# A change to a kernel

A Trainium2 kernel in raw Bass. Each change is traced through the code before it is run; then its result is given, and at the end why.

## The inputs

From the reference program:

~~~python
kernel_name = 'mk_adaln_ffn_d1_seqx_r4_1088e7'
~~~

The reference program's inputs, by name, type and shape:

~~~text
x: float32 [64, 64, 512]
itok_B_0_7: int32 [64]
L0_cond_weights: float32 [8, 64, 64]
L0_ffn_gate_w: float32 [8, 512]
L0_ffn_expert_fc1: float32 [8, 352, 512]
L0_ffn_expert_fc2: float32 [8, 352, 512]
L0_ffn_expert_proj: float32 [8, 512, 352]
L0_ffn_shared_fc1: float32 [1408, 512]
L0_ffn_shared_fc2: float32 [1408, 512]
L0_ffn_shared_proj: float32 [512, 1408]
L0_ffn_shared_gate_w: float32 [1, 512]
~~~

## The kernel

This version passes the check below. Parts that the changes do not touch are left out, as marked.

~~~python
from contextlib import ExitStack
import concourse.bass as bass
from concourse import mybir
ALU = mybir.AluOpType
ACT = mybir.ActivationFunctionType
AX_X = mybir.AxisListType.X
F32 = mybir.dt.float32
F32R = mybir.dt.float32r
BF16 = mybir.dt.bfloat16
I32 = mybir.dt.int32
U32 = mybir.dt.uint32
P = 128
BATCH, CIN, C = 64, 64, 512
DOUT = 64
# ... lines 15 to 23 stand in the diff
FCH = [(0, 128), (128, 128), (256, 96)]
FS = 1408
SCH = FS // P
PARTS = [list(range(0, 5)), list(range(5, 11))]
REGION = [[0, 1, 2, 3, 4], [3, 4, 5, 0, 1, 2]]
EARLY = [2, 3]
BT = 4
BLOCKS = TILES // BT
BN = BT * P
TS = 256
# ... lines 34 to 40 stand in the diff
_at = 0
for _name, _n in (("ident", P), ("before", P), ("rev", E * TILES), ("col", P), ("pidx", 1),
                  ("choice_tile", CHOICES), ("thr", THR), ("xtile", XT)):
    CONST[_name] = (_at, _n)
    _at += _n
NCONST = _at
def build_program(nc, x, subj, cond_w, gates, ew12, ewp, sw12, swp, consts, out):
    xf_dram = nc.dram_tensor("xf_rows", (TOKENS, C), F32, kind="Internal").ap()
    xt_dram = nc.dram_tensor("xf_transposed", (TILES, P, C), F32, kind="Internal").ap()
# ... lines 50 to 54 left out
    with ctx:
        def sb(name, shape, dt):
            return ctx.enter_context(nc.sbuf_tensor(name, shape, dt))
        def sem(name):
            return ctx.enter_context(nc.semaphore(name))
        cst = sb("cst", [P, NCONST], F32)
        gate_w = sb("gate_w", [P, KC, E + 1], F32)
        subj_sb = sb("subj_sb", [1, BATCH], I32)
        before_bf = sb("before_bf", [P, P], BF16)
        ones_bf = sb("ones_bf", [P, P], BF16)
        col_bf = sb("col_bf", [P, P], BF16)
        ctile_bf = sb("ctile_bf", [P, CHOICES], BF16)
# ... lines 67 to 77 left out
        x_hi = sb("x_hi", [P, KC, BN], F32R)
        x_lo = sb("x_lo", [P, KC, BN], F32R)
# ... lines 80 to 91 left out
        xt = sb("xt", [P, 2, KC, P], F32)
        xt_in = sb("xt_in", [P, BT, C], F32)
        free_at = [0]
        def temp(*shape, dt=F32, parts=P):
            n = 1
            for d in shape:
                n *= d
            words = n if dt != BF16 else n // 2
            a = raw12[0:parts, free_at[0]:free_at[0] + words]
            free_at[0] += words
            assert free_at[0] <= 5632
            a = a if dt == F32 else a.bitcast(dt)
            names = "abc"[:len(shape)]
            return a if len(shape) == 1 else a.rearrange(
                f"p ({' '.join(names)}) -> p {' '.join(names)}", **dict(zip(names, shape)))
        top1, top2, tmp, rest, total, scan = (temp(E, TILES) for _ in range(6))
        both_bf = temp(E, TILES, dt=BF16)
        small = temp(8, TILES)
        cmp_thr = temp(E, THR)
        percnt = temp(8, E)
        cmp_tile = temp(XT, E - 1, parts=1)
        te_f = temp(XT, parts=1)
        posf = temp(CHOICES)
        hi_i = temp(CHOICES, dt=I32)
# ... lines 116 to 126 stand in the diff
        ident = const("ident")
# ... lines 128 to 137 stand in the diff
        frow_stored = [sem(f"frow_stored{i}") for i in range(4)]
        ft_done = sem("ft_done")
        fxt_stored = [sem(f"fxt_stored{i}") for i in range(2)]
        fxt_ready = sem("fxt_ready")
        routed = sem("routed")
        logits_kept = sem("logits_kept")
# ... lines 144 to 148 left out
        ranks_done = sem("ranks_done")
        ranks_kept = sem("ranks_kept")
        ids_ready = sem("ids_ready")
        ids_used = sem("ids_used")
        routing_done = sem("routing_done")
        class Ffn:
            def __init__(self, n):
# ... lines 156 to 158 left out
                self.rows_loaded = [sem(f"{n}_rows{i}") for i in range(2)]
                self.t_done = sem(f"{n}_t_done")
                self.x_hi = sem(f"{n}_x_hi")
                self.x_lo = sem(f"{n}_x_lo")
# ... lines 163 to 168 left out
                self.o_kept = sem(f"{n}_o_kept")
        shared = [Ffn("s0"), Ffn("s1")]
# ... lines 171 to 178 left out
        def at_least(eng, s, value):
            if not isinstance(value, int) or value > 0:
                eng.wait_ge(s, value)
        def all_xf_stored(eng):
            for u in range(4):
                eng.wait_ge(frow_stored[u], 16 * (TILES // 4))
# ... lines 185 to 203 left out
        def _(sp):
            def front_load(t, u):
                sp.dma_start(x_tiles[:, u, :], x_rows[bass.ds(t * P, P), :]).then_inc(fx_loaded[u], 16)
            def front_store(t, u):
                sp.wait_ge(frow_ready, t + 1)
                sp.dma_start(xf_dram[bass.ds(t * P, P), :], rows[:, u, :]).then_inc(frow_stored[u], 16)
            def front_store_xt(t, u):
# ... lines 211 to 218 stand in the diff
                front_store(t, k % 4)
            sp.dma_start(subj_sb[:, :], subj).then_inc(maps_in, 16)
# ... lines 221 to 228 stand in the diff
                f, ch = shared[n], PARTS[n][q]
                sp.dma_start(raw12[:, (q % 5) * 1024:(q % 5 + 1) * 1024], sw12[ch]).then_inc(f.raw_loaded[q], 16)
                sp.dma_start(rawp[:, q * 512:(q + 1) * 512], swp[ch]).then_inc(f.raw_loaded[q], 16)
            def load_xt(n, b):
                sp.dma_start(xt_in[:, :, :], xt_dram[bass.ds(b * BT, BT), :, :].rearrange("r p n -> p r n")
                             ).then_inc(shared[n].rows_loaded[0], 16)
# ... lines 235 to 237 left out
            def store_res(n, b):
                sp.wait_ge(row_summed[n], BT * (b + 1))
                sp.dma_start((part_dram, out_rows)[n][bass.ds(b * BN, BN), :].rearrange("(r p) c -> p r c", p=P),
                             res[:, :, :]).then_inc(res_stored[n], 16)
            def shared_step(n, b):
                sp.wait_ge(shared[n].x_lo, b + 1)
                load_xt(n, b + 1)
# ... lines 245 to 255 stand in the diff
                store_res(0, b)
# ... lines 257 to 285 stand in the diff
                sp.dma_start(raw12[:, u * 2816:(u + 1) * 2816], ew12[bass.ds(e, 1), :, :].rearrange("e p n -> (e p) n")
                             ).then_inc(ex.raw_loaded[u], 16)
                w = ewp[bass.ds(e, 1), :, :].rearrange("e f c -> (e f) c")
                sp.dma_start(rawp[:, u * 1536:u * 1536 + 1024].rearrange("p (k c) -> p k c", k=2),
                             w[0:256, :].rearrange("(k p) c -> p k c", p=P)).then_inc(ex.raw_loaded[u], 16)
                sp.dma_start(rawp[0:96, u * 1536 + 1024:(u + 1) * 1536], w[256:F, :]).then_inc(ex.raw_loaded[u], 16)
            sp.wait_ge(routing_done, 1)
# ... lines 293 to 299 stand in the diff
                sp.dma_start(slot_dram[bass.ds(i * TS, TS), :].rearrange("(r p) c -> p r c", p=P),
                             res[:, 2 * u:2 * u + 2, :]).then_inc(y_stored[u], 16)
# ... lines 302 to 305 left out
            with sp.Fori(0, (XT - 3) // 2) as it:
# ... lines 307 to 314 left out
            sp.wait_ge(shared[1].w_lo, 1)
            load_raw(1, 5)
            store_y(XT - 1, 0)
            sp.wait_ge(res_stored[0], 16 * BLOCKS)
# ... lines 319 to 323 left out
            sp.wait_ge(res_stored[1], 16 * BLOCKS)
        @block.gpsimd
        def _(pool):
# ... lines 327 to 343 left out
            def gather_rows(i, u):
# ... lines 345 to 347 left out
                for r in range(2):
                    s = 2 * u + r
                    pool.indirect_dma_start(rows[:, s, :], None, xf_dram,
                                            bass.IndirectOffsetOnAxis(idx_stage[:, s:s + 1].bitcast(U32), 0),
                                            ).then_inc(ex.rows_loaded[u], 16)
# ... lines 353 to 367 left out
            pool.wait_ge(ex.rows_loaded[0], 32 * ((XT + 1) // 2))
# ... lines 369 to 374 left out
        def _(pe):
            def front_map(t, k, bank, loads):
                pe.wait_ge(fx_loaded[k % 4], 16 * loads)
                pe.wait_ge(map_ready, 2 * (t + 1))
                pe.matmul(bank[:, :], wblk[:, k % 4, :], x_tiles[:, k % 4, :], start=True, stop=True).then_inc(cond_done, 1)
# ... lines 380 to 421 stand in the diff
                for k in ks:
                    m = pe.transpose(bank_t[r % 2][:, k * P:(k + 1) * P], source[:, k * P:(k + 1) * P], ident)
                if KC - 1 in ks:
                    m.then_inc(f.t_done, 1)
            def product(dst, stat, moving, first, last, small=None):
                (sh, sl), (mh, ml) = stat, moving
                for i, (a, m) in enumerate(((sh, mh), (sh, ml), (sl, mh))):
                    mm = pe.matmul(dst, a, m, start=(first and i == 0), stop=(last and i == 2))
# ... lines 430 to 447 stand in the diff
                    for h in range(2):
                        for k in range(KC):
                            a = REGION[n][j] * 1024 + k * 256 + h * P
                            m = product(bank_h[2 * (j % 2) + h][:, :], (w12_hi[:, a:a + P], w12_lo[:, a:a + P]),
                                        (x_hi[:, k, :], x_lo[:, k, :]), k == 0, k == KC - 1)
# ... lines 453 to 466 stand in the diff
                    pe.wait_ge(logits_kept, LEAD + SLOTS * b + 3)
                for j in range(chunks):
                    if r == 0:
                        pe.wait_ge(f.h_lo, b * chunks + j + 1)
                        if isinstance(b, int) and b == 0:
                            pe.wait_ge(f.w_lo, 2 * j + 2)
                    c = slice(r * P, (r + 1) * P)
                    w = slice(REGION[n][j] * 512, (REGION[n][j] + 1) * 512)
                    m = product(bank_o[r % 2][:, :], (h_hi[:, j, c], h_lo[:, j, c]),
                                (wp_hi[:, w], wp_lo[:, w]), j == 0, j == chunks - 1)
                    if j == chunks - 1:
                        m.then_inc(f.o_full, 1)
# ... lines 479 to 525 stand in the diff
            for r in range(BT):
                shared_row(0, BLOCKS - 1, r)
            def expert_stage1(i, u):
                pe.wait_ge(ex.x_lo, 2 * (i + 1))
                pe.wait_ge(ex.w_lo, PIECES * i + KC)
                for j, (f0, fn) in enumerate(FCH):
                    at_least(pe, ex.h_mul, 3 * (i - 1) + j + 1)
# ... lines 533 to 538 left out
            def expert_stage2(i, u, following):
                pe.wait_ge(ex.w_lo, PIECES * (i + 1))
                if isinstance(i, int) and i == 0:
                    pe.wait_ge(shared[0].o_kept, TILES)
# ... lines 543 to 558 left out
            def expert_step(i, it, u):
                expert_stage1(i, u)
                pe.wait_ge(ex.rows_loaded[1 - u], 32 * (it + 1 + u))
# ... lines 562 to 569 left out
            pe.wait_ge(ex.o_kept, 2 * XT)
# ... lines 571 to 574 left out
            for r in range(BT):
                shared_row(1, BLOCKS - 1, r)
        @block.scalar
        def _(act):
            copy = lambda o, i: nc.scalar.activation(o, i, ACT.Copy)
            def front_rows(t, k, bank, stores):
                act.wait_ge(cond_done, t + 1)
                if not (isinstance(stores, int) and stores == 0):
# ... lines 583 to 595 stand in the diff
                act.wait_ge(f.t_done, n + r + 1)
                copy(x_hi[:, :, r * P:(r + 1) * P], bank_t[r % 2][:, :].rearrange("p (k t) -> p k t", k=KC)
                     ).then_inc(f.x_hi, 1)
            def split_shared(n, q):
# ... lines 600 to 606 stand in the diff
                        split_shared(n, j + ahead)
# ... lines 608 to 640 stand in the diff
            def split_w(i, u, part):
                pieces = list(expert_pieces(u))
                for k in part:
                    raw, hi, _ = pieces[k]
                    copy(hi, raw).then_inc(ex.w_hi, 1)
            def w_waits(i, u, loads):
                act.wait_ge(ex.raw_loaded[u], 48 * loads)
                at_least(act, ex.o_full, 2 * (i - 1))
            def keep_y(i, u, it):
                for r in range(2):
# ... lines 651 to 653 left out
                    copy(res[:, 2 * u + r, :], bank_o[r][:, :]).then_inc(ex.o_kept, 1)
            def expert_gate(i, j):
                fn = FCH[j][1]
                act.wait_ge(ex.h_full, 3 * i + j + 1)
                nc.scalar.activation(g_sb[0:fn, j * TS:(j + 1) * TS], bank_h[j][0:fn, 0:TS], ACT.Silu).then_inc(ex.g_ready, 1)
# ... lines 659 to 671 left out
            act.wait_ge(shared[0].o_full, TILES)
            split_w(0, 0, range(KC, PIECES))
            act.wait_ge(res_stored[0], 16 * BLOCKS)
# ... lines 675 to 686 left out
            with act.Fori(1, BLOCKS - 1) as b:
                shared_step(1, b)
            gates(1, BLOCKS - 1)
        @block.vector
        def _(dve):
            steps = [0]
            def link(ins):
# ... lines 694 to 704 stand in the diff
                if not (isinstance(stores, int) and stores == 0):
                    dve.wait_ge(fxt_stored[k % 2], 16 * stores)
                nc.vector.tensor_copy(xt[:, k % 2, :, :], bank[:, :].rearrange("p (k t) -> p k t", k=KC)
                                      ).then_inc(fxt_ready, 1)
            def front_logits(t, bank):
# ... lines 710 to 728 stand in the diff
            def over_e(a):
                return a.rearrange("p e t -> p t e")
            def spread(a):
                return a.unsqueeze(1).to_broadcast([P, E, TILES])
            def flat(a):
                return a.rearrange("p e t -> p (e t)")
# ... lines 735 to 740 left out
            def route_first():
# ... lines 742 to 744 left out
            def route_second():
# ... lines 746 to 748 left out
                nc.vector.tensor_tensor(tmp[:, :, :], lg, spread(small[:, 0, :]), ALU.subtract).then_inc(shifted, 1)
            def route_weights():
                dve.wait_ge(exps, 2)
                link(nc.vector.tensor_reduce(small[:, 3, :], over_e(tmp[:, :, :]), AX_X, ALU.add))
                link(nc.vector.reciprocal(p_top[:, 0, :], small[:, 3, :]))
                link(nc.vector.tensor_tensor(p_top[:, 1, :], p_top[:, 0, :], small[:, 2, :], ALU.mult))
                link(nc.vector.memset(tmp[:, :, :], 0.0))
# ... lines 756 to 763 stand in the diff
                ends = scan[:, :, TILES - 1:TILES].rearrange("p e t -> p (e t)")
                link(nc.vector.tensor_copy(prev[:, 1:E], ends[:, 0:E - 1]))
                link(nc.vector.tensor_tensor(cnt, ends, prev, ALU.subtract))
                link(nc.vector.tensor_tensor(cmp_thr[:, :, :], cnt.unsqueeze(2).to_broadcast([P, E, THR]),
                                             const("thr").unsqueeze(1).to_broadcast([P, E, THR]), ALU.is_gt))
                link(nc.vector.tensor_reduce(tiles, cmp_thr[:, :, :], AX_X, ALU.add))
            def tile_experts():
# ... lines 771 to 779 left out
            def choice_slots():
# ... lines 781 to 783 left out
                for k, mask in enumerate((top1, top2)):
                    link(nc.vector.tensor_tensor(tmp[:, :, :], mask[:, :, :], total[:, :, :], ALU.mult))
                    link(nc.vector.tensor_reduce(posf[:, k * TILES:(k + 1) * TILES], over_e(tmp[:, :, :]), AX_X, ALU.add))
            def slot_places():
                slots = slot_of[:, :, :].rearrange("p k t -> p (k t)")
                link(nc.vector.tensor_copy(slots, posf[:, :]))
                nc.vector.tensor_scalar(hi_i[:, :], slots, 7, None, ALU.logical_shift_right)
                link(nc.vector.tensor_scalar(lo_i[:, :], slots, P - 1, None, ALU.bitwise_and))
# ... lines 792 to 811 stand in the diff
                g = slice(tok * width, (tok + 1) * width)
                dve.wait_ge(f.g_ready, n + 1)
                nc.vector.tensor_tensor(h_sb[0:fn, g], bank2, g_sb[0:fn, g], ALU.mult).then_inc(f.h_mul, 1)
# ... lines 815 to 817 left out
                nc.vector.tensor_tensor(h_lo[0:fn, j, 0:width], h_sb[0:fn, g], h_hi[0:fn, j, 0:width], ALU.subtract
                                        ).then_inc(f.h_lo, 1)
            def rest_x(f, n, r):
                dve.wait_ge(f.x_hi, n + 1)
                c = slice(r * P, (r + 1) * P)
                nc.vector.tensor_tensor(x_lo[:, :, c], bank_t[r % 2][:, :].rearrange("p (k t) -> p k t", k=KC),
                                        x_hi[:, :, c], ALU.subtract).then_inc(f.x_lo, 1)
            def split_shared(n, q):
                for k, (raw, hi, lo) in enumerate(shared_pieces(n, q)):
# ... lines 827 to 846 stand in the diff
            def row_sum(n, b, r):
                f, t = shared[n], b * BT + r
                dve.wait_ge(f.o_full, t + 1)
                nc.vector.scalar_tensor_tensor(out=res[:, r, :], in0=bank_o[r % 2][:, :], scalar=s_gate[:, bass.ds(t, 1)],
                                               in1=res[:, r, :], op0=ALU.mult, op1=ALU.add).then_inc(f.o_kept, 1)
                if n == 0:
                    return
                dve.wait_ge(f.o_kept, t + 1)
                dve.wait_ge(picked_in[r % 2], 32 * (b * 2 + r // 2 + 1))
                for k in range(2):
                    last = nc.vector.scalar_tensor_tensor(out=res[:, r, :], in0=picked[:, r % 2, k, :],
                                                          scalar=p_top[:, k, bass.ds(t, 1)],
                                                          in1=res[:, r, :], op0=ALU.mult, op1=ALU.add)
                    if k == 0:
# ... lines 861 to 898 stand in the diff
                for k in part:
                    raw, hi, lo = pieces[k]
                    dve.wait_ge(ex.w_hi, PIECES * i + k + 1)
                    nc.vector.tensor_tensor(lo, raw, hi, ALU.subtract).then_inc(ex.w_lo, 1)
            def expert_hidden(i, j):
                fn = FCH[j][1]
                hidden(ex, 3 * i + j, j, fn, TS, bank_h[j][0:fn, TS:2 * TS], j)
# ... lines 906 to 914 left out
            dve.wait_ge(res_loaded[0], 16 * BLOCKS)
# ... lines 916 to 932 left out
            dve.wait_ge(res_loaded[1], 16 * BLOCKS)
            for r in range(BT):
                row_sum(1, BLOCKS - 1, r)
def constants():
    import numpy as np
    c = {
# ... lines 939 to 941 left out
        "col": np.tile(np.arange(P), (P, 1)),
        "pidx": np.arange(P)[:, None],
        "choice_tile": np.tile(np.arange(CHOICES) % TILES, (P, 1)),
# ... lines 945 to 948 left out
def kernel(x, itok_B_0_7, L0_cond_weights, L0_ffn_gate_w, L0_ffn_expert_fc1, L0_ffn_expert_fc2, L0_ffn_expert_proj,
# ... lines 950 to 954 left out
    gates = np.concatenate([np.asarray(L0_ffn_gate_w), np.asarray(L0_ffn_shared_gate_w)], axis=0)
# ... lines 956 to 978 left out
~~~

## The check

Each version is built for the chip and then run in the instruction-level simulator with its race detector on. The run must end, and the outputs must be finite and agree with the reference within bounds. A version can fail by a data race, a semaphore race, a deadlock, NaN or inf, wrong values, a read of memory that it has not written, or a refusal by the build. The simulator fills memory that was never written with NaN and refuses most reads of bytes that still belong to an earlier tile.

## Change 1, to the kernel above

~~~diff
--- before.py
+++ after.py
@@ -15,9 +15,10 @@
 NSUB = 8
 TOKENS = BATCH * DOUT
 TILES = TOKENS // P
-LEAD = 8
+LEAD = 4
 SLOTS = 8
-FRONT_BLOCKS = (TILES - LEAD) // SLOTS
+FULL = (TILES - LEAD) // SLOTS
+LAST = (TILES - LEAD) % SLOTS
 KC = C // P
 E = 8
 F = 352
@@ -34,7 +35,7 @@
 XT = 2 * TOKENS // TS + E - 1
 HALVES = 2 * XT
 CHOICES = 2 * TILES
-GRP = 16
+GRP = 8
 THR = TOKENS // TS
 BIG = -3.0e38
 CONST = {}
@@ -116,11 +117,11 @@
         lo_i = temp(CHOICES, dt=I32)
         half_bf = temp(CHOICES, dt=BF16)
         lane_bf = temp(CHOICES, dt=BF16)
-        ids_bf = temp(GRP, 2, HALVES, dt=BF16)
+        ids_bf = [temp(GRP, 2, HALVES, dt=BF16) for _ in range(2)]
         tok_f = temp(HALVES)
         pick_bf = picked[:, :, :, :].rearrange("p a b c -> p (a b c)").bitcast(BF16)
-        is_lane = pick_bf[:, 0:GRP * P].rearrange("p (g n) -> p g n", g=GRP)
-        is_half = pick_bf[:, GRP * P:GRP * (P + HALVES)].rearrange("p (g n) -> p g n", g=GRP)
+        is_lane = pick_bf[:, 0:2 * GRP * P].rearrange("p (u g n) -> p u g n", u=2, g=GRP)
+        is_half = pick_bf[:, 2 * GRP * P:GRP * (2 * P + HALVES)].rearrange("p (g n) -> p g n", g=GRP)
         def const(name, parts=P):
             a, n = CONST[name]
             return cst[0:parts, a:a + n]
@@ -128,10 +129,14 @@
         bank_t = [ctx.enter_context(nc.psum_tensor(f"bank_t{i}", [P, 512], F32)) for i in range(2)]
         bank_o = [ctx.enter_context(nc.psum_tensor(f"bank_o{i}", [P, 512], F32)) for i in range(2)]
         bank_h = [ctx.enter_context(nc.psum_tensor(f"bank_h{i}", [P, 512], F32)) for i in range(4)]
+        lead_bank = bank_t + bank_o
         consts_in = sem("consts_in")
+        ident_in = sem("ident_in")
+        gate_w_in = sem("gate_w_in")
         fx_loaded = [sem(f"fx_loaded{i}") for i in range(4)]
         maps_in = sem("maps_in")
         map_zeroed = sem("map_zeroed")
+        lead_hi = sem("lead_hi")
         map_ready = sem("map_ready")
         cond_done = sem("cond_done")
         frow_ready = sem("frow_ready")
@@ -211,8 +216,13 @@
                 sp.wait_ge(fxt_ready, t + 1)
                 sp.dma_start(xt_dram[bass.ds(t, 1), :, :].rearrange("t p n -> (t p) n"),
                              xt[:, u, :, :].rearrange("p k t -> p (k t)")).then_inc(fxt_stored[u], 16)
-            def front_slot(t, k, load):
-                front_store_xt(t - 1, (k - 1) % 2)
+            def lead_store(t):
+                front_store(t, t)
+                sp.wait_ge(fxt_ready, t + 1)
+                sp.dma_start(xt_dram[t], xt_in[:, t, :]).then_inc(fxt_stored[t % 2], 16)
+            def front_slot(t, k, load, follows=True):
+                if follows:
+                    front_store_xt(t - 1, (k - 1) % 2)
                 if load:
                     sp.wait_ge(cond_done, t + 1)
                     front_load(t + 4, k % 4)
@@ -221,8 +231,7 @@
             for k in range(2):
                 sp.dma_start(maps[64 * k:64 * k + 64, :, :], cond_w.rearrange("s c d -> c s d")).then_inc(maps_in, 16)
             front_load(0, 0)
-            sp.dma_start(cst[:, :], consts).then_inc(consts_in, 16)
-            sp.dma_start(gate_w[:, :, :], gates).then_inc(consts_in, 16)
+            sp.dma_start(cst[:, 0:P], consts[:, 0:P]).then_inc(ident_in, 16)
             for t in range(1, 4):
                 front_load(t, t)
             def load_raw(n, q):
@@ -245,11 +254,14 @@
                 store_res(n, b)
                 sp.wait_ge(res_stored[n], 16 * (b + 1))
                 load_res(n, b + 1)
-            def front_step(b, loads):
+            def front_step(b):
+                first = isinstance(b, int) and b == 0
                 for k in range(SLOTS):
-                    front_slot(LEAD + SLOTS * b + k, k, k < loads)
-                    if k == 1:
+                    front_slot(LEAD + SLOTS * b + k, k, True, not first or k > 0)
+                    if k == (4 if first else 1):
                         sp.wait_ge(shared[0].x_lo, b + 1)
+                        if first:
+                            sp.wait_ge(routed, LEAD)
                         for u in range(2):
                             sp.wait_ge(fxt_stored[u], 16 * (2 * b + 4))
                         load_xt(0, b + 1)
@@ -257,29 +269,28 @@
                 sp.wait_ge(res_stored[0], 16 * (b + 1))
                 load_res(0, b + 1)
             load_raw(0, 0)
+            sp.dma_start(gate_w[:, :, :], gates).then_inc(gate_w_in, 16)
             for t in range(4):
-                if t:
-                    front_store_xt(t - 1, (t - 1) % 2)
                 sp.wait_ge(cond_done, t + 1)
                 front_load(t + 4, t)
-                front_store(t, t)
+                if t == 0:
+                    load_raw(0, 1)
+            load_raw(0, 2)
+            for t in range(LEAD):
+                lead_store(t)
+            load_raw(0, 3)
+            load_raw(0, 4)
             load_res(0, 0)
-            for t in range(4, LEAD):
-                front_slot(t, t, True)
-                if t == 4:
-                    for u in range(2):
-                        sp.wait_ge(fxt_stored[u], 32)
-                    load_xt(0, 0)
-                    load_raw(0, 1)
-            for q in range(2, len(PARTS[0])):
-                load_raw(0, q)
-            with sp.Fori(0, FRONT_BLOCKS - 1) as b:
-                front_step(b, SLOTS)
-            front_step(FRONT_BLOCKS - 1, SLOTS - 4)
+            sp.dma_start(cst[:, P:NCONST], consts[:, P:NCONST]).then_inc(consts_in, 16)
+            front_step(0)
+            with sp.Fori(1, FULL) as b:
+                front_step(b)
+            for k in range(LAST):
+                front_slot(LEAD + SLOTS * FULL + k, k, False)
             front_store_xt(TILES - 1, 1)
             for u in range(2):
                 sp.wait_ge(fxt_stored[u], 16 * (TILES // 2))
-            with sp.Fori(FRONT_BLOCKS, FRONT_BLOCKS + 3) as b:
+            with sp.Fori(FULL, BLOCKS - 1) as b:
                 shared_step(0, b)
             def load_expert(i, u):
                 e = sp.value_load(tile_expert[0:1, bass.ds(i, 1)], min_val=0, max_val=E - 1)
@@ -293,7 +304,6 @@
             sp.wait_ge(shared[0].w_lo, 2 * len(PARTS[0]))
             load_expert(0, 0)
             load_expert(1, 1)
-            shared_step(0, BLOCKS - 2)
             store_res(0, BLOCKS - 1)
             def store_y(i, u):
                 sp.wait_ge(ex.o_kept, 2 * (i + 1))
@@ -380,42 +390,41 @@
             def front_transpose(t, k, c, bank):
                 if c == 0:
                     pe.wait_ge(frow_ready, t + 1)
-                    at_least(pe, fxt_ready, t)
+                    if not (isinstance(t, int) and t < LEAD):
+                        pe.wait_ge(fxt_ready, t)
                 m = pe.transpose(bank[:, c * P:(c + 1) * P], rows[:, k % 4, c * P:(c + 1) * P], ident)
                 if c == KC - 1:
                     m.then_inc(ft_done, 1)
-            def front_route(t, k, c, bank):
+            def front_route(t, k, c, bank, source=None):
                 if c == 0:
                     pe.wait_ge(fxt_ready, t + 1)
-                    at_least(pe, logits_kept, t)
-                m = pe.matmul(bank[:, 0:E + 1], xt[:, k % 2, c, :], gate_w[:, c, :], start=(c == 0), stop=(c == KC - 1))
+                    if not (isinstance(t, int) and t < 2):
+                        pe.wait_ge(logits_kept, t)
+                m = pe.matmul(bank[:, 0:E + 1], xt[:, k % 2, c, :] if source is None else source, gate_w[:, c, :], start=(c == 0), stop=(c == KC - 1))
                 if c == KC - 1:
                     m.then_inc(routed, 1)
             for t in range(LEAD):
-                at_least(pe, frow_ready, t - 1)
-                front_map(t, t, bank_h[t % 2], t // 4 + 1)
-                if t == 1:
-                    pe.wait_ge(consts_in, 32)
+                front_map(t, t, bank_h[t], 1)
+            pe.wait_ge(ident_in, 16)
+            for t in range(LEAD):
                 for c in range(KC):
-                    if t >= 1:
-                        front_transpose(t - 1, t - 1, c, bank_t[(t - 1) % 2])
+                    front_transpose(t, t, c, lead_bank[t])
+            pe.wait_ge(gate_w_in, 16)
+            pe.wait_ge(frow_ready, LEAD)
+            for t in range(2):
                 for c in range(KC):
-                    if t >= 2:
-                        front_route(t - 2, t - 2, c, bank_o[t % 2])
-            def front_piece(b, k, c, bank):
+                    front_route(t, t, c, bank_h[2 + t], xt_in[:, t, c * P:(c + 1) * P])
+            def front_piece(b, k, c, bank, slots):
                 t = LEAD + SLOTS * b + k
-                front_transpose(t - 1, k - 1, c, bank_t[1])
-                front_route(t - 2, k - 2, c, bank)
+                lead = isinstance(b, int) and b == 0
+                if k <= slots and not (lead and k == 0):
+                    front_transpose(t - 1, k - 1, c, bank_t[1])
+                if k <= slots + 1:
+                    front_route(t - 2, k - 2, c, bank, xt_in[:, t - 2, c * P:(c + 1) * P] if lead and k < 2 else None)
             def front_slot_map(b, k):
                 t = LEAD + SLOTS * b + k
                 pe.wait_ge(frow_ready, t)
                 front_map(t, k, bank_t[0], 2 * b + (LEAD + k) // 4 + 1)
-            def last_piece(k, c):
-                if k == 0:
-                    front_transpose(TILES - 1, 3, c, bank_t[1])
-                    front_route(TILES - 2, 0, c, bank_o[1])
-                else:
-                    front_route(TILES - 1, 1, c, bank_o[1])
             def transpose_rows(f, n, r, source, ks=range(KC)):
                 if 0 in ks:
                     at_least(pe, f.x_lo, n + r - 1)
@@ -430,18 +439,16 @@
                     if small:
                         small(i)
                 return mm
-            def shared_stage1(n, b, between=None, front=False, last_front=False):
+            def shared_stage1(n, b, between=None, front=0):
                 f, chunks = shared[n], len(PARTS[n])
                 pe.wait_ge(f.x_lo, b + 1)
                 for j in range(chunks):
                     if isinstance(b, int) and b == 0:
                         pe.wait_ge(f.w_lo, 2 * j + 1)
-                    if front or last_front:
+                    if front:
                         if j == 0:
                             at_least(pe, f.o_kept, BT * b)
-                            if isinstance(b, int) and b == 0:
-                                pe.wait_ge(frow_ready, LEAD)
-                        if j == 1 and not (isinstance(b, int) and b == 0):
+                        if j == 1:
                             pe.wait_ge(logits_kept, LEAD + SLOTS * b - 2)
                     last = max(q for q in range(-2, j) if q % chunks % 2 == j % 2)
                     at_least(pe, f.h_mul, b * chunks + last + 1)
@@ -453,14 +460,12 @@
                             if h == 1 and k == KC - 1:
                                 m.then_inc(f.h_full, 1)
                             if h == 1 and front:
-                                front_piece(b, j, k, bank_o[1])
-                            if h == 1 and last_front and j < 2:
-                                last_piece(j, k)
-                    if front:
+                                front_piece(b, j, k, bank_o[1], front)
+                    if j < front:
                         front_slot_map(b, j)
                     if between:
                         between(j)
-            def shared_row(n, b, r, front=False):
+            def shared_row(n, b, r, front=0):
                 f, chunks = shared[n], len(PARTS[n])
                 at_least(pe, f.o_kept, b * BT + r - 1)
                 if front and r == 1:
@@ -479,47 +484,42 @@
                     if front and r < 3 and j >= 1:
                         if r == 0 and j == 1:
                             pe.wait_ge(f.h_mul, b * chunks + chunks - 1)
-                        front_piece(b, chunks + r, j - 1, bank_h[3])
-                if front and r < 3:
+                        front_piece(b, chunks + r, j - 1, bank_h[3], front)
+                if r < 3 and chunks + r < front:
                     front_slot_map(b, chunks + r)
-            def shared_step(n, b, between=None, front=False, last_front=False):
-                shared_stage1(n, b, between, front, last_front)
+            def shared_step(n, b, between=None, after_row=None, front=0):
+                shared_stage1(n, b, between, front)
                 for r in range(BT):
                     shared_row(n, b, r, front)
-            def rank_products(j):
-                if j != 0:
-                    return
+                    if after_row:
+                        after_row(r)
+            def rank_products():
                 both = both_bf[:, :, :].rearrange("p e t -> p (e t)")
                 pe.wait_ge(both_ready, 1)
-                pe.wait_ge(shared[0].o_kept, (FRONT_BLOCKS + 1) * BT)
-                pe.matmul(bank_o[0][:, 0:E * TILES], before_bf[:, :], both, start=True, stop=True)
-                pe.matmul(bank_o[1][:, 0:E * TILES], ones_bf[:, :], both, start=True, stop=True).then_inc(ranks_done, 1)
+                pe.matmul(bank_t[0][:, 0:E * TILES], before_bf[:, :], both, start=True, stop=True)
+                pe.matmul(bank_t[1][:, 0:E * TILES], ones_bf[:, :], both, start=True, stop=True).then_inc(ranks_done, 1)
             def slot_table(g):
-                if g >= CHOICES // GRP:
-                    return
+                pe.wait_ge(ids_ready, g + 1)
                 if g == 0:
-                    pe.wait_ge(shared[0].o_kept, (FRONT_BLOCKS + 2) * BT)
-                pe.wait_ge(ids_ready, g + 1)
+                    pe.wait_ge(ranks_kept, 1)
                 for j in range(GRP):
-                    m = pe.matmul(bank_o[0][:, 0:2 * HALVES], is_lane[:, j, :],
-                                  ids_bf[:, j, :, :].rearrange("p a b -> p (a b)"),
+                    m = pe.matmul(bank_t[0][:, 0:2 * HALVES], is_lane[:, g % 2, j, :],
+                                  ids_bf[g % 2][:, j, :, :].rearrange("p a b -> p (a b)"),
                                   start=(g == 0 and j == 0), stop=(g == CHOICES // GRP - 1 and j == GRP - 1))
                 m.then_inc(ids_used, 1)
-            shared_step(0, 0, front=True)
-            with pe.Fori(1, FRONT_BLOCKS) as b:
-                shared_step(0, b, front=True)
-            shared_step(0, FRONT_BLOCKS, last_front=True)
-            shared_stage1(0, FRONT_BLOCKS + 1, rank_products)
-            pe.wait_ge(ranks_kept, 1)
-            for r in range(BT):
-                shared_row(0, FRONT_BLOCKS + 1, r)
-            shared_stage1(0, FRONT_BLOCKS + 2, slot_table)
+            def at(steps):
+                return lambda j: [step() for step in steps.get(j, [])]
+            def table(g):
+                return [lambda: slot_table(g)]
+            shared_step(0, 0, front=SLOTS)
+            with pe.Fori(1, FULL) as b:
+                shared_step(0, b, front=SLOTS)
+            shared_step(0, FULL, front=LAST)
+            shared_step(0, FULL + 1, at({3: [rank_products]}))
+            shared_step(0, FULL + 2, None, at({0: table(0)}))
+            shared_step(0, FULL + 3, at({0: table(1), 2: table(2), 3: table(3), 4: table(4)}), at({0: table(5)}))
+            shared_stage1(0, BLOCKS - 1, at({1: table(6), 2: table(7)}))
             pe.wait_ge(routing_done, 1)
-            for r in range(BT):
-                shared_row(0, FRONT_BLOCKS + 2, r)
-            for b in range(FRONT_BLOCKS + 3, BLOCKS - 1):
-                shared_step(0, b)
-            shared_stage1(0, BLOCKS - 1)
             pe.wait_ge(ex.rows_loaded[0], 32)
             for r in range(2):
                 transpose_rows(ex, 0, r, rows[:, r, :])
@@ -583,13 +583,11 @@
                     act.wait_ge(frow_stored[k % 4], 16 * stores)
                     act.wait_ge(ft_done, t - 3)
                 copy(rows[:, k % 4, :], bank[:, :]).then_inc(frow_ready, 1)
-            for t in range(LEAD):
-                front_rows(t, t, bank_h[t % 2], t // 4)
             def front_slot(b, k):
                 front_rows(LEAD + SLOTS * b + k, k, bank_t[0], 2 * b + (LEAD + k) // 4)
             def split_xt(n, b):
                 f = shared[n]
-                act.wait_ge(f.rows_loaded[0], 16 * (b + 1))
+                act.wait_ge(f.rows_loaded[0], 16 * (b + n))
                 copy(x_hi[:, :, :].rearrange("p k (r t) -> p r k t", r=BT),
                      xt_in[:, :, :].rearrange("p r (k t) -> p r k t", k=KC)).then_inc(f.x_hi, 1)
             def split_x(f, n, r):
@@ -600,7 +598,7 @@
                 act.wait_ge(shared[n].raw_loaded[q], 32)
                 for raw, hi, _ in shared_pieces(n, q):
                     copy(hi, raw).then_inc(shared[n].w_hi, 1)
-            def gates(n, b, ahead=0, front=False):
+            def gates(n, b, ahead=0, front=0):
                 f, chunks = shared[n], len(PARTS[n])
                 for j in range(chunks):
                     if ahead and j + ahead < chunks:
@@ -608,33 +606,41 @@
                     act.wait_ge(f.h_full, b * chunks + j + 1)
                     nc.scalar.activation(g_sb[:, (j % 2) * BN:(j % 2 + 1) * BN], bank_h[2 * (j % 2)][:, :], ACT.Silu
                                          ).then_inc(f.g_ready, 1)
-                    if front:
+                    if j < front:
                         front_slot(b, j)
             def block_gate(b):
                 act.wait_ge(logits_kept, BT * (b + 1))
                 nc.scalar.activation(s_gate[:, bass.ds(b * BT, BT)],
                                      logits[:, E, bass.ds(b * BT, BT)], ACT.Sigmoid).then_inc(gate_ready, 1)
-            def shared_step(n, b, ahead=0, front=False):
+            def shared_step(n, b, ahead=0, front=0):
                 gates(n, b, ahead, front)
                 if n == 0:
                     block_gate(b)
+                late = SLOTS - 1 if front == SLOTS else len(PARTS[0])
+                for k in range(len(PARTS[0]), late):
+                    front_slot(b, k)
                 split_xt(n, b + 1)
-                if front:
-                    for k in range(len(PARTS[0]), SLOTS):
-                        front_slot(b, k)
+                for k in range(late, front):
+                    front_slot(b, k)
             def routing_exps():
                 act.wait_ge(shifted, 1)
                 nc.scalar.activation(tmp[:, :, :], tmp[:, :, :], ACT.Exp).then_inc(exps, 1)
                 nc.scalar.activation(small[:, 2, :], small[:, 2, :], ACT.Exp).then_inc(exps, 1)
+            for t in range(LEAD):
+                front_rows(t, t, bank_h[t], 0)
             split_shared(0, 0)
-            split_xt(0, 0)
+            for t in range(LEAD):
+                act.wait_ge(fxt_ready, t + 1)
+                copy(x_hi[:, :, t * P:(t + 1) * P], xt_in[:, t, :].rearrange("p (k t) -> p k t", k=KC)
+                     ).then_inc(lead_hi, 1)
             split_shared(0, 1)
-            shared_step(0, 0, EARLY[0], True)
-            with act.Fori(1, FRONT_BLOCKS) as b:
-                shared_step(0, b, front=True)
-            shared_step(0, FRONT_BLOCKS)
+            shared_step(0, 0, EARLY[0], SLOTS)
+            with act.Fori(1, FULL) as b:
+                shared_step(0, b, front=SLOTS)
+            shared_step(0, FULL, front=LAST)
+            shared_step(0, FULL + 1)
             routing_exps()
-            with act.Fori(FRONT_BLOCKS + 1, BLOCKS - 1) as b:
+            with act.Fori(FULL + 2, BLOCKS - 1) as b:
                 shared_step(0, b)
             gates(0, BLOCKS - 1)
             block_gate(BLOCKS - 1)
@@ -694,11 +700,6 @@
                 steps[0] += 1
                 ins.then_inc(dve_step, 1)
                 dve.wait_ge(dve_step, steps[0])
-            dve.wait_ge(consts_in, 32)
-            nc.vector.memset(ones_bf[:, :], 1.0)
-            nc.vector.tensor_copy(before_bf[:, :], const("before"))
-            nc.vector.tensor_copy(col_bf[:, :], const("col"))
-            link(nc.vector.tensor_copy(ctile_bf[:, :], const("choice_tile")))
             def front_xt(t, k, bank, stores):
                 dve.wait_ge(ft_done, t + 1)
                 at_least(dve, routed, t - 1)
@@ -710,19 +711,12 @@
                 dve.wait_ge(routed, t + 1)
                 nc.vector.tensor_copy(logits[:, :, bass.ds(t, 1)].rearrange("p e t -> p (e t)"), bank[:, 0:E + 1]
                                       ).then_inc(logits_kept, 1)
-            for t in range(1, LEAD):
-                front_xt(t - 1, t - 1, bank_t[(t - 1) % 2], (t - 1) // 2)
-                if t >= 2:
-                    front_logits(t - 2, bank_o[t % 2])
-            def front_slot(b, k):
+            def front_slot(b, k, slots):
                 t = LEAD + SLOTS * b + k
-                front_xt(t - 1, k - 1, bank_t[1], 4 * b + (LEAD + k - 1) // 2)
-                front_logits(t - 2, bank_o[1] if k < len(PARTS[0]) else bank_h[3])
-            def front_last(j):
-                if j == 0:
-                    front_xt(TILES - 1, 3, bank_t[1], (TILES - 1) // 2)
-                if j < 2:
-                    front_logits(TILES - 2 + j, bank_o[1])
+                if k <= slots and not (isinstance(b, int) and b == 0 and k == 0):
+                    front_xt(t - 1, k - 1, bank_t[1], 4 * b + (LEAD + k - 1) // 2)
+                if k <= slots + 1:
+                    front_logits(t - 2, bank_o[1] if k < len(PARTS[0]) else bank_h[3])
             lg = logits[:, 0:E, :]
             rev = const("rev").rearrange("p (e t) -> p e t", e=E)
             prev, cnt, tiles, upto, first, off, zero = (percnt[:, k, :] for k in range(7))
@@ -756,8 +750,8 @@
                 link(nc.vector.memset(percnt[:, :, :], 0.0))
             def expert_starts():
                 dve.wait_ge(ranks_done, 1)
-                nc.vector.tensor_copy(flat(rest), bank_o[0][:, 0:E * TILES])
-                nc.vector.tensor_copy(flat(total), bank_o[1][:, 0:E * TILES]).then_inc(ranks_kept, 1)
+                nc.vector.tensor_copy(flat(rest), bank_t[0][:, 0:E * TILES])
+                nc.vector.tensor_copy(flat(total), bank_t[1][:, 0:E * TILES]).then_inc(ranks_kept, 1)
                 dve.wait_ge(ranks_kept, 1)
                 link(nc.vector.tensor_tensor_scan(out=flat(scan), data0=flat(total), data1=flat(tmp), initial=0.0,
                                                   op0=ALU.add, op1=ALU.add))
@@ -792,20 +786,20 @@
                 nc.vector.tensor_copy(half_bf[:, :], hi_i[:, :])
                 link(nc.vector.tensor_copy(lane_bf[:, :], lo_i[:, :]))
             def choice_ids(g):
-                at_least(dve, ids_used, g)
+                at_least(dve, ids_used, g - 1)
                 c = slice(g * GRP, (g + 1) * GRP)
-                nc.vector.tensor_tensor(is_lane, col_bf[:, :].unsqueeze(1).to_broadcast([P, GRP, P]),
+                nc.vector.tensor_tensor(is_lane[:, g % 2, :, :], col_bf[:, :].unsqueeze(1).to_broadcast([P, GRP, P]),
                                         lane_bf[:, c].unsqueeze(2).to_broadcast([P, GRP, P]), ALU.is_equal)
                 link(nc.vector.tensor_tensor(is_half, col_bf[:, 0:HALVES].unsqueeze(1).to_broadcast([P, GRP, HALVES]),
                                              half_bf[:, c].unsqueeze(2).to_broadcast([P, GRP, HALVES]), ALU.is_equal))
-                nc.vector.tensor_scalar(ids_bf[:, :, 0, :], is_half, const("pidx"), None, ALU.mult)
-                nc.vector.tensor_tensor(ids_bf[:, :, 1, :], is_half,
+                nc.vector.tensor_scalar(ids_bf[g % 2][:, :, 0, :], is_half, const("pidx"), None, ALU.mult)
+                nc.vector.tensor_tensor(ids_bf[g % 2][:, :, 1, :], is_half,
                                         ctile_bf[:, c].unsqueeze(2).to_broadcast([P, GRP, HALVES]), ALU.mult
                                         ).then_inc(ids_ready, 1)
             def slot_tokens():
                 dve.wait_ge(ids_used, CHOICES // GRP)
-                link(nc.vector.tensor_copy(tok_f[:, :], bank_o[0][:, 0:HALVES]))
-                link(nc.vector.scalar_tensor_tensor(out=tok_f[:, :], in0=bank_o[0][:, HALVES:2 * HALVES], scalar=float(P),
+                link(nc.vector.tensor_copy(tok_f[:, :], bank_t[0][:, 0:HALVES]))
+                link(nc.vector.scalar_tensor_tensor(out=tok_f[:, :], in0=bank_t[0][:, HALVES:2 * HALVES], scalar=float(P),
                                                     in1=tok_f[:, :], op0=ALU.mult, op1=ALU.add))
                 nc.vector.tensor_copy(token_of[:, :], tok_f[:, :]).then_inc(routing_done, 1)
             def hidden(f, n, j, fn, width, bank2, tok):
@@ -827,20 +821,18 @@
                     dve.wait_ge(shared[n].w_hi, 2 * q + k + 1)
                     nc.vector.tensor_tensor(lo, raw, hi, ALU.subtract).then_inc(shared[n].w_lo, 1)
             def rest_xt(n, b):
-                dve.wait_ge(shared[n].x_hi, b + 1)
+                dve.wait_ge(shared[n].x_hi, b + n)
                 nc.vector.tensor_tensor(x_lo[:, :, :].rearrange("p k (r t) -> p r k t", r=BT),
                                         xt_in[:, :, :].rearrange("p r (k t) -> p r k t", k=KC),
                                         x_hi[:, :, :].rearrange("p k (r t) -> p r k t", r=BT), ALU.subtract
                                         ).then_inc(shared[n].x_lo, 1)
-            def hiddens(n, b, ahead=0, between=None, front=False, last_front=False):
+            def hiddens(n, b, ahead=0, between=None, front=0):
                 f, chunks = shared[n], len(PARTS[n])
                 for j in range(chunks):
                     if ahead and j + ahead < chunks:
                         split_shared(n, j + ahead)
                     if front:
-                        front_slot(b, j)
-                    if last_front:
-                        front_last(j)
+                        front_slot(b, j, front)
                     hidden(f, b * chunks + j, j, P, BN, bank_h[2 * (j % 2) + 1][:, :], j % 2)
                     if between:
                         between(j)
@@ -861,38 +853,54 @@
                         last.then_inc(pick_half, 1)
                         dve.wait_ge(pick_half, t + 1)
                 last.then_inc(picked_used, 1)
-            def shared_tail(n, b, front=False):
+            def shared_tail(n, b, front=0):
                 if n == 0:
                     dve.wait_ge(gate_ready, b + 1)
                 dve.wait_ge(res_loaded[n], 16 * (b + 1))
                 for r in range(BT):
                     if front and r < 3:
-                        front_slot(b, len(PARTS[0]) + r)
+                        front_slot(b, len(PARTS[0]) + r, front)
                     row_sum(n, b, r)
-                    if r == 0:
+                    if r == (2 if front == SLOTS else 0):
                         rest_xt(n, b + 1)
             def steps_of(at):
                 return lambda j: at[j]() if j in at else None
+            for t in range(LEAD):
+                dve.wait_ge(ft_done, t + 1)
+                nc.vector.tensor_copy(xt_in[:, t, :], lead_bank[t][:, :]).then_inc(fxt_ready, 1)
             split_shared(0, 0)
-            rest_xt(0, 0)
+            for t in range(LEAD):
+                dve.wait_ge(lead_hi, t + 1)
+                c = slice(t * P, (t + 1) * P)
+                lo = nc.vector.tensor_tensor(x_lo[:, :, c], xt_in[:, t, :].rearrange("p (k t) -> p k t", k=KC),
+                                             x_hi[:, :, c], ALU.subtract)
+            lo.then_inc(shared[0].x_lo, 1)
+            for t in range(2):
+                front_logits(t, bank_h[2 + t])
             split_shared(0, 1)
-            hiddens(0, 0, EARLY[0], front=True)
-            shared_tail(0, 0, front=True)
-            with dve.Fori(1, FRONT_BLOCKS) as b:
-                hiddens(0, b, front=True)
-                shared_tail(0, b, front=True)
-            hiddens(0, FRONT_BLOCKS, between=steps_of({2: route_first, 3: route_second}), last_front=True)
-            shared_tail(0, FRONT_BLOCKS)
+            hiddens(0, 0, EARLY[0], front=SLOTS)
+            shared_tail(0, 0, front=SLOTS)
+            with dve.Fori(1, FULL) as b:
+                hiddens(0, b, front=SLOTS)
+                shared_tail(0, b, front=SLOTS)
+            hiddens(0, FULL, front=LAST)
+            shared_tail(0, FULL, front=LAST)
+            dve.wait_ge(consts_in, 16)
+            nc.vector.memset(ones_bf[:, :], 1.0)
+            nc.vector.tensor_copy(before_bf[:, :], const("before"))
+            nc.vector.tensor_copy(col_bf[:, :], const("col"))
+            link(nc.vector.tensor_copy(ctile_bf[:, :], const("choice_tile")))
+            hiddens(0, FULL + 1, between=steps_of({0: route_first, 1: route_second}))
+            shared_tail(0, FULL + 1)
             route_weights()
-            hiddens(0, FRONT_BLOCKS + 1, between=steps_of({1: expert_starts, 2: tile_experts, 3: choice_slots, 4: slot_places}))
-            shared_tail(0, FRONT_BLOCKS + 1)
-            choice_ids(0)
-            hiddens(0, FRONT_BLOCKS + 2, between=lambda j: choice_ids(j + 1) if j + 1 < CHOICES // GRP else slot_tokens() if j == 4 else None)
-            shared_tail(0, FRONT_BLOCKS + 2)
-            for b in range(FRONT_BLOCKS + 3, BLOCKS - 1):
-                hiddens(0, b)
-                shared_tail(0, b)
-            hiddens(0, BLOCKS - 1)
+            expert_starts()
+            hiddens(0, FULL + 2, between=steps_of({0: tile_experts, 1: choice_slots, 2: slot_places, 3: lambda: choice_ids(0)}))
+            shared_tail(0, FULL + 2)
+            choice_ids(1)
+            hiddens(0, FULL + 3, between=lambda j: choice_ids(j + 2) if j < 4 else None)
+            shared_tail(0, FULL + 3)
+            choice_ids(6)
+            hiddens(0, BLOCKS - 1, between=steps_of({0: lambda: choice_ids(7), 2: slot_tokens}))
             dve.wait_ge(gate_ready, BLOCKS)
             def split_w(i, u, part):
                 pieces = list(expert_pieces(u))
~~~

### Trace

1. The diff in order.
 - Constants: LEAD 8→4, SLOTS 8, so FULL=(32-4)//8=3 and LAST=4; GRP 16→8. ids_bf becomes two buffers and is_lane gets two halves.
 - PSUM and semaphores: `lead_bank = bank_t + bank_o`; new ident_in, gate_w_in and lead_hi.
 - SP: split cst load, lead_store from xt_in, front_step(0) peeled, LAST slots, shared_step for blocks 3..6.
 - PE: maps into bank_h[0..3], transposes into lead_bank, tiles 0..3 routed from xt_in, rank and slot products moved to bank_t.
 - ACT: lead copies into x_hi, waits changed to `b + n`, split_xt placed before slot 7.
 - DVE: lead copies into xt_in, constant copies moved to after block 3, routing spread over blocks 4..7.

2. Space. The old ids_bf was 16·2·78/2 = 1248 words; the new pair is 2·624 = 1248. In pick_bf, 2·8·128 + 8·78 = 2672 bf16, and `GRP * (2 * P + HALVES)` = 8·334 = 2672, less than before. The PSUM aliases add no bank.

3. Lead maps. `front_map(t, t, bank_h[t], 1)` waits for fx_loaded[t] at 16; the reload of that slot waits for `cond_done, t + 1`, so no second increment can meet it. ACT copies with stores=0 into four fresh rows slots. How wblk is built is left out.

4. Lead transposes. They read ident after ident_in 16 and rows after frow_ready t+1. The second cst load covers other columns. DVE evacuates each bank after ft_done t+1.

5. Routes 0 and 1 write bank_h[2] and bank_h[3], which ACT read. `pe.wait_ge(frow_ready, LEAD)` stands before them, and they wait for fxt_ready 1 and 2. Stage 1 at j=1 overwrites both banks; does DVE finish first? Tile 2's route at j=0 waits for logits_kept 2, and the j=1 wait is 4+0-2=2.

6. Tile 2's route goes to bank_o[1], which is lead_bank[3] with transposed tile 3, and waits for fxt_ready 3 and logits_kept 2. Could it overwrite unread data? Stage 1 opens with `pe.wait_ge(f.x_lo, b + 1)`. x_lo 1 follows lead_hi 4, and ACT gave that after fxt_ready 4. Ordered. bank_t[0], first rewritten by the map of tile 4, is covered by the fxt_ready 1 wait of route 0.

7. xt_in is overwritten by load_xt(0,1) in front_step(0), k=4. Its readers are ACT and DVE (x_lo 1), PE for tiles 0 to 3 (`routed, LEAD`), and the lead stores (fxt_stored 64 on both). 64 on semaphore 0 means tiles 0, 2, 4, 6, on semaphore 1 tiles 1, 3, 5, 7. The store of tile 7 is issued by front_slot(8,4) just before, so the data for block 1 (tiles 4..7) is in DRAM and the wait can be met.

8. Middle trip b=1. At k=1 stores up to tile 12 are issued; the wait is 96. Could tile 12's partial increments fill in for tile 10? DVE writes tile 12's xt only after stores=4+4//2=6, i.e. 96, so tile 10 has landed. Tiles 8..11 for block 2 are covered.

9. Reuse of xt: tile 4 waits for fxt_stored[0] 32, tile 6 for 48, tile 11 (b=1,k=0, parity 1) for 80 = tiles 1,3,5,7,9. Rows: tile 4 waits for frow_stored[0] 16 and ft_done 1; tile 8 for 32. Tile index mod 4 equals k mod 4, since LEAD is 4.

10. Counts on x. Block 0 no longer uses rows_loaded or x_hi, so block 1 waits for 16·(1+0)=16 and x_hi 1; x_lo becomes 2, as stage 1 of block 1 expects. For n=1, b+n is the old b+1.

11. Deadlock in a front block? ACT does slots 5 and 6, then split_xt, which needs SP's load at k=4 (b=0) or k=1. SP gets there on slots 0..4 only. DVE takes front_slot 7 (xt of slot 6) at r=2, then rest_xt. PE's map 7 follows row 2 and needs frow_ready of slot 6, already given. ACT's slot 7 follows. No cycle.

12. Last front block, b=3. Loads reached tile 4+16+7+4=31 in block 2. Maps are j=0..3, the transpose of 31 is at k=4, its route at k=5 in bank_h[3]. PE's row 1 waits for logits_kept 31, which DVE gives at j=4. SP's four slots plus front_store_xt(31,1) complete 256 on each fxt_stored.

13. Block 4 has front=0, so its j=1 lacks the logits_kept wait; bank_h[3] held tile 31's logits. DVE reads them before row_sum 0 of block 3, and PE's row 2 there waits for o_kept 13. DVE is strict FIFO, as the Trainium skill's TensorE page says, so the read is over. No collision.

14. Rank products in bank_t, block 4 after j=3. both_ready comes from DVE's route steps at j=0 or 1 (the lines are left out). bank_t's last readers were covered by frow_ready 32 and fxt_ready 32. The bf16 constants were linked before block 4. The exponentials follow ACT's block 4, and DVE's route_weights follows its tail; expert_starts then finds ranks_done given. The temps in raw12 are first written later than before, after all splits.

15. Slot tables. choice_ids(g) waits for ids_used g-1, exactly the last use of buffer g%2. Trips: table 0 after row 0 of block 5 needs ids(0) at DVE j=3. In block 6 table 1 needs ids(1) after tail 5; table 2 (after j=2) needs ids(2) at j=0, which needs used 1; table 3 needs ids(3), used 2; table 4 needs ids(4), used 3; table 5 after row 0 needs ids(5), used 4. Then ids(6) needs used 5, ids(7) used 6, table 7 follows j=2 of block 7, and slot_tokens waits for 8. All earlier on PE.

16. is_half has a single buffer and the ids_used wait is weaker. Its readers are DVE instructions only, and between groups stands a `hidden` whose waits for DVE's own later h_mul and h_hi increments cover those reads. The link still covers the write before the reads. It closes.

17. Accumulation in bank_t[0]: start at g=0, j=0, after ranks_kept. The Trainium skill's PSUM page says first_mm clears bits only in its own bank and quadrants; interleaved groups use bank_h and bank_o. Nothing else starts in bank_t[0] until the transposes, which follow routing_done, given after slot_tokens read it.

18. SP reaches routing_done after the steps for blocks 3..6. Block 7's stage 1 needs only load_xt(0,7), already issued. Expert loads over the temps come after routing_done; store_res(0,7) follows them.

19. No fault found. The riskiest access is route 2 over bank_o[1], closed by the x_lo wait; next, load_xt over xt_in, closed by routed, x_lo and fxt_stored. Left-out map-building lines are the remaining doubt. Forecast: it passes.

Verdict before the run: it passes the check (chance of passing: 82 in 100).

### Result

The version passed the check.

## Why change 1 passed

A near version failed with a data race:

~~~text
PsumBankConflict: PSUM bank conflict (core 0): Activation READ(bank_t0) and the earlier DVE READ(bank_t0) both use PSUM bank 0, partitions 0-31, and nothing orders them: the earlier instruction is DVE instruction #1 and engine Activation is only synchronized with DVE instructions through #0.
Prior Instruction I-4995 : DVE TensorCopy wait:S[ft_done]>=1 out=[dt.float32@xt_in_set:[[2048, 128], [1, 512]]] in=[dt.float32@bank_t0_set:[[512, 128], [1, 512]]]  update:S[fxt_ready]++1
[cut]
~~~

From that version to this one:

~~~diff
--- before.py
+++ after.py
@@ -631,7 +631,7 @@
             split_shared(0, 0)
             for t in range(LEAD):
-                act.wait_ge(ft_done, t + 1)
-                hi = copy(x_hi[:, :, t * P:(t + 1) * P], lead_bank[t][:, :].rearrange("p (k t) -> p k t", k=KC))
-                hi.then_inc(lead_hi, 1)
+                act.wait_ge(fxt_ready, t + 1)
+                copy(x_hi[:, :, t * P:(t + 1) * P], xt_in[:, t, :].rearrange("p (k t) -> p k t", k=KC)
+                     ).then_inc(lead_hi, 1)
             split_shared(0, 1)
             shared_step(0, 0, EARLY[0], SLOTS)
@@ -822,5 +822,5 @@
                     nc.vector.tensor_tensor(lo, raw, hi, ALU.subtract).then_inc(shared[n].w_lo, 1)
             def rest_xt(n, b):
-                dve.wait_ge(shared[n].x_hi, b + 1)
+                dve.wait_ge(shared[n].x_hi, b + n)
                 nc.vector.tensor_tensor(x_lo[:, :, :].rearrange("p k (r t) -> p r k t", r=BT),
                                         xt_in[:, :, :].rearrange("p r (k t) -> p r k t", k=KC),
@@ -873,5 +873,5 @@
                 dve.wait_ge(lead_hi, t + 1)
                 c = slice(t * P, (t + 1) * P)
-                lo = nc.vector.tensor_tensor(x_lo[:, :, c], lead_bank[t][:, :].rearrange("p (k t) -> p k t", k=KC),
+                lo = nc.vector.tensor_tensor(x_lo[:, :, c], xt_in[:, t, :].rearrange("p (k t) -> p k t", k=KC),
                                              x_hi[:, :, c], ALU.subtract)
             lo.then_inc(shared[0].x_lo, 1)
~~~

The riskiest place is the lead phase: the four transposed tiles sit in `lead_bank`, and both ACT and DVE need them. In that phase this version lets only DVE read those banks: `nc.vector.tensor_copy(xt_in[:, t, :], lead_bank[t][:, :]).then_inc(fxt_ready, 1)`. ACT waits with `act.wait_ge(fxt_ready, t + 1)` and copies from `xt_in` in SBUF. DVE's later subtract for `x_lo` also reads `xt_in`. So no ACT read of a transposed lead tile can meet DVE's.

The near version had ACT wait for `ft_done` and copy straight from `lead_bank[t]`. DVE's TensorCopy I-4995 carries `wait:S[ft_done]>=1`, the same semaphore, so nothing ordered the pair. The message names both reads on bank_t0. The Activation instruction's own line is cut, but the ACT copy for t=0 is the likely partner. The near version's DVE subtract read the bank as well, but behind `lead_hi`. The `rest_xt` wait, `b + 1` there and `b + n` here, is a separate repair of a count: block 0 raises `lead_hi` and not `x_hi`, so block 1 can wait only for `x_hi` 1. It has no part in the reported race.

The deciding rule stands in the message and in the Trainium skill's PSUM page: two engines on one bank and quadrant need an order, even when both only read. The later reuse of those banks is kept right by `x_lo`, which follows all four lead copies, and by the `fxt_ready` waits.

On a chip. No chip run of this version is shown, and a pass in the simulator leaves that open.

The trace in hindsight. The forecast was right. Step 6 came nearest to the deciding fact: lead_hi 4 is given "after fxt_ready 4", so ACT follows DVE's evacuation. Step 4 has DVE evacuate each bank, but no step asks whether ACT and DVE read one bank at once, the fault that the near version shows. The reuse of banks, the `xt_in` overwrite and the slot-table handshakes recount correctly: 64 and 96 on `fxt_stored`, 31 on `logits_kept`, 13 on `o_kept`. Step 3 leaves the building of `wblk` open, and step 14 the place where `both_ready` is raised, both on left-out lines; the pass settles both for the simulator only.

To carry over. When a change makes a PSUM bank feed a second engine, check that the two engines' accesses are ordered by a semaphore even if both only read; a common wait on the producer, such as `ft_done`, does not order them.
